# A change to a kernel

A Trainium2 kernel in raw Bass. Each change is traced through the code before it is run; then its result is given, and at the end why.

## The inputs

From the reference program:

~~~python
kernel_name = 'mk_adaln_attn_ffn_d1_seqx_r8_0cfcb1'
~~~

The reference program's inputs, by name, type and shape:

~~~text
x: float32 [8, 128, 128]
cond_1024: float32 [8, 128]
L0_cond_Wx: float32 [128, 128]
L0_cond_Wh: float32 [128, 128]
L0_cond_b: float32 [128]
L0_attn_latent_w: float32 [128, 36]
L0_attn_latent_b: float32 [36]
L0_attn_Wd_w: float32 [16, 128, 36]
L0_attn_Wd_b: float32 [16, 36]
L0_attn_out_w: float32 [576, 128]
L0_attn_out_b: float32 [128]
L0_cond2_conv_b: float32 [128]
L0_cond2_Wp: float32 [128, 128]
L0_cond2_bp: float32 [128]
L0_cond2_Ws: float32 [128, 64]
L0_cond2_bs: float32 [64]
L0_cond2_A_log: float32 [64]
L0_cond2_dt_log: float32 [64]
L0_cond2_Wo: float32 [64, 128]
L0_cond2_bo: float32 [128]
L0_ffn_Wqkv: float32 [6, 128, 3072]
L0_ffn_q_scale: float32 [6, 64]
L0_ffn_k_scale: float32 [6, 64]
L0_ffn_Wo: float32 [6, 1024, 128]
L0_ffn_ln_g: float32 [6, 128]
L0_ffn_ln_b: float32 [6, 128]
L0_ffn_W1: float32 [6, 128, 682]
L0_ffn_b1: float32 [6, 682]
L0_ffn_W2: float32 [6, 341, 128]
L0_ffn_b2: float32 [6, 128]
~~~

## The kernel

This version passes the check below. Parts that the changes do not touch are left out, as marked.

~~~python
from contextlib import ExitStack
import concourse.bass as bass
import numpy as np
from concourse import mybir
ALU = mybir.AluOpType
ACT = mybir.ActivationFunctionType
AX_X = mybir.AxisListType.X
F32 = mybir.dt.float32
BF16 = mybir.dt.bfloat16
F32R = mybir.dt.float32r
I32 = mybir.dt.int32
P = 128
NB = 8
T = 128
D = 128
MASKED = -1e30
AH, AL = 16, 36
ODD = 64
SN = 64
DEPTH, FH, FD, WIN = 6, 16, 64, 32
INNER = FH * FD
FI = 341
FI_CUTS = [(0, 128), (128, 256), (256, FI)]
HALF = FD // 2
UNITS = DEPTH * NB
PV_CUTS = [(0, 6), (6, 11), (11, 16)]
BANK = 512
TANH_CLAMP = 7.99881172180175781
SMALL_SQ = float(np.float32(0.0004) * np.float32(0.0004))
TANH_N = (-2.76076847742355e-16, 2.00018790482477e-13, -8.60467152213735e-11, 5.12229709037114e-08,
          1.48572235717979e-05, 6.37261928875436e-04, 4.89352455891786e-03)
TANH_Q = (1.19825839466702e-06, 1.18534705686654e-04, 2.26843463243900e-03, 4.89352518554385e-03)
BLOCKS = (TANH_N[0:4], TANH_N[3:7], TANH_Q)
CLEAR = ((0, 0, 0), (0, 2, 5), (0, 3, 8))
UPPER = -4096
REST_BANKS_H, REST_BANKS_X = (2, 3), (4, 6)
SUM_BANKS_X = REST_BANKS_H
OWN_BANKS = (5, 7)
Q_TERMS = 7
OFFSET = 12.0
UNROLL = 4
RING = 4
def constants():
    half = np.arange(0, FD, 2, dtype=np.float32)
# ... lines 45 to 49 left out
    scale = (base[None, :] ** power[:, None]).astype(np.float32)
# ... lines 51 to 58 left out
    return {
# ... lines 60 to 63 left out
        "masks": np.stack([np.tile(causal, (1, 4)), np.tile(window, (1, 4))], 1).astype(np.float32),
    }
def parts_of(c, mask):
    c = np.float32(c)
    upper = (c.view(np.int32) & np.int32(mask)).view(np.float32)
    return float(upper), float(c - upper)
def heads_of(tile, n, d=FD):
    return tile.rearrange("p (h d) -> p h d", d=d)
def program(nc, A, out):
    ctx = ExitStack()
    with ctx:
        def sb(name, shape, dt=F32):
            return ctx.enter_context(nc.sbuf_tensor(name, shape, dt))
        def sem(name):
            return ctx.enter_context(nc.semaphore(name))
        bank = ctx.enter_context(nc.psum_tensor("bank", [P, 8, BANK], F32))
# ... lines 80 to 120 left out
        X = sb("X", [P, NB, D])
        with nc.sbuf_tensor("diag_h", [P, 2, NB, D], F32R) as diag_h, nc.sbuf_tensor(
# ... lines 123 to 150 left out
        ss = sb("ss", [P, 4, 8])
        rs = sb("rs", [P, 4, 8])
        halfs = sb("halfs", [P, 8])
        eps = sb("eps", [P, 1])
        warm = sb("warm", [P, 2])
        qk = sb("qk", [P, 4, BANK])
        xm = sb("xm", [P, 2, D])
        xmb = sb("xmb", [P, 2, D])
        stats = sb("stats", [P, 2, 6])
        mv = sb("mv", [P, 2])
        rstd = sb("rstd", [P, 2])
        xn = sb("xn", [P, D])
        xnT = sb("xnT", [D, T])
        gate_in = sb("gate_in", [P, FI])
        gate_g = sb("gate_g", [P, FI])
        val = sb("val", [P, FI])
        hg = sb("hg", [P, FI])
        hgT = sb("hgT", [P, 3, T])
        o_fin = sb("o_fin", [P, NB, D])
        w_part = sb("w_part", [P, 2, 2, D], F32R)
        part = sb("part", [P, 2, NB])
        own_at = [0, 0]
        def own(which, *shape):
            size, at = int(np.prod(shape)), own_at[which]
            own_at[which] = at + size
            flat = bank[:, OWN_BANKS[which], at:at + size]
            if len(shape) == 1:
                return flat
            names = "abc"[:len(shape)]
            return flat.rearrange("p (%s) -> p %s" % (" ".join(names), " ".join(names)),
                                  **dict(zip(names[1:], shape[1:])))
        pre = own(0, NB)
        offset = sb("offset", [P, 2])
        offset16 = sb("offset16", [1, D + BANK], BF16)
        signs = sb("signs", [P, 2])
        f_keep = own(0, NB, 3, 4)
        f_add = sb("f_add", [P, NB, 3, 4])
# ... lines 188 to 201 left out
        h_now = sb("h_now", [P, NB])
# ... lines 203 to 212 left out
        minus_eye = qk[:, 2, 0:P]
        adds = [qkv_w[:, n, :].rearrange("p (n i c) -> p n i c", n=NB, c=3) for n in range(2)]
        bias_at = [tile[:, :, D - 1, 2] for tile in adds]
        chain = [qkv_w[:, n, :].rearrange("p (n i) -> p n i", n=NB) for n in range(2)]
        ring = nc.dram_tensor('diag_ring', (RING, P, 2, NB, D), F32, kind='Internal').ap()
# ... lines 218 to 224 left out
        pool_up = sem("pool_up")
        ones_ready = sem("ones_ready")
        xT_pe = sem("xT_pe")
        xT_sb = sem("xT_sb")
        cond_pe = sem("cond_pe")
        cond_ready = sem("cond_ready")
        bp_pe = sem("bp_pe")
        bpc_ready = sem("bpc_ready")
        rnn_const = sem("rnn_const")
        w_split = sem("w_split")
        rnn_op = sem("rnn_op")
        h_ready = sem("h_ready")
        split_h = sem("split_h")
        x_split = sem("x_split")
        guess_placed = sem("guess_placed_h")
        minus_placed = sem("minus_placed_h")
        diag_upper_h = sem("diag_upper_h")
        diag_lower_h = [sem("diag_lower_h%d" % half) for half in range(2)]
        diag_x_ready = [sem("diag_x%d" % half) for half in range(2)]
        zeros_ready = sem("zeros_ready")
        diag_x_sent = sem("diag_x_sent")
        ring_clear = sem("ring_clear")
        tri_h_first = sem("tri_h_first")
        tri_h_second = sem("tri_h_second")
        tri_x = sem("tri_x")
        x_scanned = sem("x_scanned")
        less_guess = sem("less_guess_x")
        tri_h_mid = sem("tri_h_mid")
        banks_begun = sem("banks_begun")
        sum_ready = [sem("sum_h"), sem("sum_x")]
        h_made = sem("h_made")
        h_static = sem("h_static")
        own_const = sem("own_const")
        guessed = sem("guessed_x")
        diff_ready = sem("diff_h")
        rest_ready = [sem("rest_h"), sem("rest_x")]
        rest_placed = [sem("rest_placed_h"), sem("rest_placed_x")]
# ... lines 262 to 328 left out
        val_ready = sem("val_ready")
        mul_ready = sem("mul_ready")
# ... lines 331 to 335 left out
        LAYER_LOADS = 7 * 16
        IN_CONST, IN_ATT, IN_GATE = 8 * 16, 11 * 16, 8 * 16
        block = ctx.enter_context(nc.Block())
        def slots(eng, units, stages, slot):
            def run(i):
                slot(i, i % 2, *(0 <= i - n < units for n in range(stages)), i < units - 1)
            for i in range(4):
                run(i)
            with eng.Fori(2, units // 2 - 1) as pair:
                slot(2 * pair, 0, *[True] * stages, True)
                slot(2 * pair + 1, 1, *[True] * stages, True)
            for i in range(units - 2, units + stages - 1):
                run(i)
        def value(eng, x):
            return x if isinstance(x, int) else eng.snap(x)
        def place(eng, unit):
            return value(eng, unit % NB), value(eng, unit // NB), value(eng, (unit // NB) % 2)
        def one(tile, n):
            return tile[:, n] if isinstance(n, int) else tile[:, bass.ds(n, 1)].rearrange(
                "p a n -> p (a n)")
        def column(name):
            return A[name].rearrange("(p a) -> p a", a=1)
        def over_rows(ap, n):
            return ap.rearrange("(a n) -> a n", a=1).to_broadcast([P, n])
        @block.sync
        def _(sp):
# ... lines 362 to 398 left out
                def row(name):
                    return A[name][bass.ds(layer, 1)]
# ... lines 401 to 410 left out
            def send_diagonals_x(step, slot):
                for d in range(2):
                    src = x_part[d][:, step, :] if isinstance(step, int) else x_part[d][:, bass.ds(step, 1), :].rearrange(
                        "p a n -> p (a n)")
                    dst = bass.AP(ring.tensor, (slot * P * 2 + d) * NB * D, [[2 * NB * D + 1, P], [D, NB], [1, 1]])
                    sp.dma_start(dst, src.unsqueeze(2), allow_slow_non_contiguous=True).then_inc(diag_x_sent, 16)
            def bring_diagonals_x(slot, half):
                rows = slice(4 * half, 4 * half + 4)
                sp.dma_start(diag[1][:, :, rows, :].bitcast(F32), ring[slot][:, :, rows, :]).then_inc(diag_x_ready[half], 16)
            def clear_ring(slot):
                for d in range(2):
                    sp.dma_start(ring[slot][:, d], o_fin[:]).then_inc(ring_clear, 16)
# ... lines 423 to 462 left out
        def _(pool):
# ... lines 464 to 470 left out
            pool.memset(signs[:, 0:1], 1.0)
            pool.memset(signs[:, 1:2], -1.0).then_inc(rnn_const, 1)
            pool.wait_ge(rnn_const, 1)
            for block_, series in enumerate(BLOCKS):
# ... lines 475 to 500 left out
            for layer in range(DEPTH):
                for n in range(2):
                    pool.tensor_tensor(rope_l[:, layer, 2 * n:2 * n + 2, :], rope[:, 2 * n:2 * n + 2, :],
                                       qk_scale[:, n, layer, :].unsqueeze(1).to_broadcast([P, 2, FD]), ALU.mult)
            pool.wait_ge(cond_ready, 1)
            for k in range(NB):
                pool.tensor_scalar(conv_w[:, k, :], wp[:], condT[:, k:k + 1], None, ALU.mult)
            def triangle(n, src, half, done):
                rows = slice(4 * half, 4 * half + 4)
                pool.tensor_tensor(tri[n][:, rows, :], upto[:].unsqueeze(1).to_broadcast([P, 4, D]),
                                   src[:, rows].unsqueeze(2).to_broadcast([P, 4, D]), ALU.mult).then_inc(done, 1)
            def place_sums_x(half, count):
                rows = slice(4 * half, 4 * half + 4)
                src = guess_x[:, rows, 1:]
                pool.wait_ge(guessed, count)
                pool.tensor_tensor(adds[1][:, rows, :, 1], src,
                                   offset[:, 0:1].unsqueeze(2).to_broadcast([P, 4, D]), ALU.add)
                pool.tensor_scalar(adds[1][:, rows, 0:D - 1, 2], src[:, :, 0:D - 1], -1.0, OFFSET, ALU.mult, ALU.add).then_inc(
                    sum_placed[1], 1)
            def diagonal(n, d, half, values, done):
                rows = slice(4 * half, 4 * half + 4)
                pool.tensor_tensor(diag[n][:, d, rows, :], eye[:].unsqueeze(1).to_broadcast([P, 4, D]),
                                   values.unsqueeze(2).to_broadcast([P, 4, D]), ALU.mult).then_inc(done, 1)
            def minus_h(half, count):
                rows = slice(4 * half, 4 * half + 4)
                pool.wait_ge(guess_placed, count)
                pool.tensor_tensor(adds[0][:, rows, 0:D - 1, 2], adds[0][:, rows, 0:D - 1, 1],
                                   signs[:, 1:2].unsqueeze(2).to_broadcast([P, 4, D - 1]), ALU.mult).then_inc(minus_placed, 1)
            def at_step(m):
                return xT[:, bass.ds(m, 1), :].rearrange("p a n -> p (a n)")
            pool.wait_ge(in_x, 64)
            pool.tensor_scalar(minus_eye, eye[:], -1.0, None, ALU.mult).then_inc(rnn_const, 1)
            pool.wait_ge(xT_sb, 2)
            for half in range(2):
                triangle(1, xT[:, 0, :], half, tri_x)
            place_sums_x(0, 1)
            place_sums_x(1, 2)
            for half in range(2):
                triangle(1, xT[:, 1, :], half, tri_x)
            with pool.Fori(0, T) as t:
                this, two = value(pool, t + 1), value(pool, 2 * t)
                counts = [value(pool, two + n) for n in (1, 2, 3, 4)]
                pool.wait_ge(h_static, this)
                triangle(0, h_now[:], 1, tri_h_second)
                pool.wait_ge(split_h, this)
                diagonal(0, 0, 0, part[:, 0, 0:4], diag_upper_h)
                diagonal(0, 1, 0, part[:, 1, 0:4], diag_lower_h[0])
                minus_h(0, counts[0])
                diagonal(0, 0, 1, part[:, 0, 4:8], diag_upper_h)
                pool.tensor_copy(hT[:, bass.ds(t, 1), :].rearrange("p a n -> p (a n)"), h_now[:]).then_inc(h_ready, 1)
                minus_h(1, counts[1])
                pool.wait_ge(x_scanned, this)
                place_sums_x(0, counts[2])
                place_sums_x(1, counts[3])
                for half in range(2):
                    triangle(1, at_step(value(pool, t + 2)), half, tri_x)
            pool.wait_ge(h_static, T + 1)
            pool.tensor_copy(hT[:, T, :], h_now[:]).then_inc(h_ready, 1)
            pool.wait_ge(in_att, IN_ATT)
            pool.wait_ge(xT_pe, 2)
            pool.tensor_tensor(x_tok[:], x_tok[:], outb[:].unsqueeze(1).to_broadcast([P, NB, D]),
                               ALU.add).then_inc(pool_up, 1)
            def keep(i, par, new, mid, old, ahead):
                if mid:
                    pool.wait_ge(a_x1, value(pool, i))
                    pool.tensor_copy(one(X1, value(pool, i - 1)), x1s[:, 1 - par, :]).then_inc(a_kept, 1)
            slots(pool, NB, 3, keep)
            def slot(i, par, new, score, mid, old, ahead):
                def link(ins, semaphore, count):
                    ins.then_inc(semaphore, 1)
                    pool.wait_ge(semaphore, count)
                i = value(pool, i)
                def chunk(c):
# ... lines 574 to 576 left out
                    o, c_, s_ = (r.rearrange("p (h s d) -> p h s d", s=2, d=HALF)
                                 for r in (qk[:, c, :], rot_c[:, c % 2, :], rot_s[:, c % 2, :]))
                    pool.tensor_tensor(o, c_, s_[:, :, ::-1, :], ALU.add).then_inc(rot_sum, 1)
                    heads_summed = value(pool, four + (c + 1))
                    pool.wait_ge(pool_up, 1)
# ... lines 582 to 586 left out
                    pool.tensor_tensor(heads_of(qk[:, c, :], 8), heads_of(qk[:, c, :], 8),
                                       rs[:, c, :].unsqueeze(2).to_broadcast([P, 8, FD]),
                                       ALU.mult).then_inc(qk_ready, 1)
                def norm():
                    half = place(pool, i - 2)[2]
                    pool.wait_ge(var_ready, i - 1)
                    link(pool.tensor_tensor(rstd[:, 0:1], mv[:, 1:2], eps[:], ALU.add), ln_link, i - 1)
                    pool.tensor_tensor(rstd[:, 1:2], rstd[:, 0:1], halfs[:, 0:1], ALU.pow).then_inc(rstd_ready, 1)
                    pool.tensor_tensor(xmb[:, par, :], xm[:, par, :], one(b2, half), ALU.add).then_inc(xmb_ready, 1)
                if new:
                    twelve = value(pool, 12 * i)
# ... lines 598 to 604 left out
        def _(act):
            act.wait_ge(xT_pe, 2)
            act.copy(xT[:, 0:T, 4:8].rearrange("c t b -> c b t"), heads_of(bank[:, 1, :], 4, T)).then_inc(xT_sb, 1)
            act.wait_ge(bp_pe, 1)
            act.activation(bpc[:], bank[:, 3, 0:1], ACT.Identity, bias=bp[:], scale=1.0).then_inc(bpc_ready, 1)
            def lower_h():
                for n in range(4, 8):
                    ins = act.activation(diag[0][:, 1, n, :], eye[:], ACT.Copy, scale=part[:, 1, n:n + 1])
                ins.then_inc(diag_lower_h[1], 1)
            def triangle_mid():
                for n in (2, 3):
                    ins = act.activation(tri[0][:, n, :], upto[:], ACT.Copy, scale=h_now[:, n:n + 1])
                ins.then_inc(tri_h_mid, 1)
            def take_sums_x(half, count):
                sums_ = bank[:, SUM_BANKS_X[half], :]
                act.wait_ge(sum_ready[1], count)
                act.activation(guess_x[:, 4 * half:4 * half + 4, 1:], sums_.rearrange("p (n k) -> p n k", k=D),
                               ACT.Identity, bias=offset[:, 1:2], scale=1.0).then_inc(guessed, 1)
                act.activation(bank[:, REST_BANKS_X[half], :], sums_, ACT.Identity, bias=offset[:, 0:1],
                               scale=-1.0).then_inc(less_guess, 1)
            def place_guess_h(half, count):
                act.wait_ge(sum_ready[0], count)
                act.activation(adds[0][:, 4 * half:4 * half + 4, :, 1], bank[:, half, :].rearrange("p (n k) -> p n k", k=D),
                               ACT.Identity, bias=offset[:, 0:1], scale=1.0).then_inc(guess_placed, 1)
            def place_rests_x(half, count):
                act.wait_ge(rest_ready[1], count)
                act.copy(adds[1][:, 4 * half:4 * half + 4, :, 0],
                         bank[:, REST_BANKS_X[half], :].rearrange("p (n i) -> p n i", i=D)).then_inc(rest_placed[1], 1)
            def place_rests_h(half, count):
                act.wait_ge(rest_ready[0], count)
                for m in range(2):
                    rows = slice(4 * half + 2 * m, 4 * half + 2 * m + 2)
                    act.copy(adds[0][:, rows, :, 0],
                             bank[:, REST_BANKS_H[half], 2 * m * D:2 * m * D + 2 * D].rearrange(
                                 "p (n i) -> p n i", i=D)).then_inc(rest_placed[0], 1)
            act.wait_ge(in_x, 64)
            act.wait_ge(rnn_const, 2)
            act.wait_ge(x_split, 1)
            act.wait_ge(banks_begun, 1)
            for half in range(2):
                take_sums_x(half, half + 1)
            place_rests_x(0, 1)
            place_rests_x(1, 2)
            with act.Fori(0, T) as t:
                this, two = value(act, t + 1), value(act, 2 * t)
                counts = [value(act, two + n) for n in (1, 2, 3, 4)]
                act.wait_ge(h_static, this)
                triangle_mid()
                place_guess_h(0, counts[0])
                place_guess_h(1, counts[1])
                act.wait_ge(split_h, this)
                lower_h()
                place_rests_h(0, counts[0])
                place_rests_h(1, counts[1])
                act.wait_ge(sum_placed[1], counts[1])
                act.wait_ge(rest_placed[1], counts[1])
                take_sums_x(0, counts[2])
                take_sums_x(1, counts[3])
                act.wait_ge(x_scanned, this)
                place_rests_x(0, counts[2])
                place_rests_x(1, counts[3])
            def latent(i, par, new, mid, old, ahead):
                i = value(act, i)
                four = value(act, 4 * i)
                two = value(act, 2 * i)
                def exp(n, sub):
                    act.wait_ge(a_sub, sub)
                    act.activation(prob[:, 1024 * n:1024 * n + 1024], prob[:, 1024 * n:1024 * n + 1024], ACT.Exp,
                                   scale=float(D // AH) ** -0.5).then_inc(a_exp, 1)
                def probs(c):
                    act.wait_ge(a_pT, four + (c - 3))
                    act.copy(probT[:, 4 * c:4 * c + 4, :], heads_of(bank[:, 4 + c % 2, :], 4, T)).then_inc(a_pTe, 1)
                if new:
                    act.wait_ge(a_kv, i + 1)
                    act.activation(kvT[:, par, :], bank[0:ODD + AL, 7, 0:T], ACT.Identity, bias=latb[:],
                                   scale=1.0).then_inc(a_kvT, 1)
                if mid:
                    exp(1, two)
# ... lines 683 to 696 left out
                if old:
                    b = value(act, i - 2)
                    act.wait_ge(g_proj, b + 1)
                    act.activation(one(gate_zb, b), bank[0:SN, 0, 0:T], ACT.Identity, bias=bpc[0:SN, :], scale=1.0)
                    act.activation(one(gate_u, b), bank[0:SN, 0, T:2 * T], ACT.Identity, bias=bs[:], scale=1.0)
                    act.activation(one(gate_c, b), bank[SN:2 * SN, 0, 0:T], ACT.Tanh, bias=bpc[SN:2 * SN, :],
                                   scale=1.0).then_inc(g_pre, 1)
                if mid:
                    act.wait_ge(a_zT, two - 1)
# ... lines 706 to 714 left out
            act.wait_ge(g_a, 1)
            act.activation(gate_e[:], gate_e[:], ACT.Exp, scale=-1.0).then_inc(g_a, 1)
            act.wait_ge(g_a, 2)
            act.activation(gate_e[:], gate_e[:], ACT.Ln, bias=1.0).then_inc(g_a, 1)
            def bring(unit, par):
                act.wait_ge(x_ready, unit + 1)
                act.copy(xs[:, par, :], one(X, place(act, unit)[0])).then_inc(xs_ready, 1)
            def shifted(unit, par):
                act.wait_ge(xT_ready, unit + 1)
                act.copy(xsT[0:64, par, :], bank[0:64, 4, 0:T])
                act.copy(xsT[64:128, par, 1:T], bank[64:128, 4, 0:T - 1]).then_inc(xsT_ready, 1)
            def slot(i, par, new, score, mid, old, ahead):
# ... lines 727 to 729 left out
                def square(c):
                    act.wait_ge(qkv_ready, value(act, 6 * i) + (c + 1))
                    if c >= 2 or score:
                        act.wait_ge(ss_ready, four + (c - 1))
                    act.activation(sq[:, c % 2, :], bank[:, c % 2, :], ACT.Square).then_inc(sq_ready, 1)
                def values(c):
                    act.wait_ge(qkv_ready, value(act, 6 * i) + (c + 5))
                    if mid:
                        act.wait_ge(pv_ready, 3 * i - 3)
                    act.copy(v_aug[:, par, 8 * c:8 * c + 8, 0:FD], heads_of(bank[:, c, :], 8)).then_inc(v_ready, 1)
                def exp(n, sub):
                    act.wait_ge(s_sub, sub)
                    act.activation(prob[:, 1024 * n:1024 * n + 1024], prob[:, 1024 * n:1024 * n + 1024], ACT.Exp,
                                   scale=8.0).then_inc(s_exp, 1)
                def probs(c):
                    act.wait_ge(pT_ready, four + (c - 7))
                    act.copy(probT[:, 4 * c:4 * c + 4, :], heads_of(bank[:, 4 + c % 2, :], 4, T)).then_inc(pT_copied, 1)
                def turned(c):
                    act.wait_ge(qkT_ready, four + (c - 3))
                    dst = (qT, kT)[c % 2]
                    h = 4 * (c // 2)
                    act.copy(dst[:, h:h + 4, :], heads_of(bank[:, 4 + c % 2, :], 4, T)).then_inc(qkT_copied, 1)
# ... lines 752 to 758 left out
                if old:
                    layer = place(act, i - 3)[1]
                    act.wait_ge(xnT_ready, i - 2)
                    act.activation(xnT[:], bank[:, 6, 0:T], ACT.Identity, scale=ln_g[:, bass.ds(layer, 1)],
                                   bias=ln_b[:, bass.ds(layer, 1)]).then_inc(xnT_copied, 1)
                if mid:
                    probs(0)
# ... lines 766 to 783 left out
                if old:
                    act.wait_ge(gate_ready, i - 2)
                    act.activation(gate_g[:], gate_in[:], ACT.Gelu).then_inc(gelu_ready, 1)
                if ahead:
                    bring(i + 1, 1 - par)
# ... lines 789 to 792 left out
                if old:
                    act.wait_ge(hgT_ready, i - 2)
                    act.copy(hgT[:, 0:2, :], heads_of(bank[:, 7, 0:2 * T], 2, T))
                    act.copy(hgT[0:FI - 256, 2, :], bank[0:FI - 256, 7, 2 * T:3 * T]).then_inc(hgT_copied, 1)
                if ahead:
                    shifted(i + 1, 1 - par)
# ... lines 799 to 808 left out
        def _(dve):
# ... lines 810 to 828 left out
            def step(ins):
                count[0] += 1
                ins.then_inc(rnn_op, 1)
                return count[0]
            def after(n):
                dve.wait_ge(rnn_op, n)
            def upper(dst, src):
                return step(dve.tensor_scalar(dst.bitcast(I32), src.bitcast(I32), UPPER, None, ALU.bitwise_and))
            def tt(dst, a, b, op):
                return step(dve.tensor_tensor(dst, a, b, op))
            def open_step(this):
                dve.wait_ge(h_made, this)
                dve.tensor_copy(h_now[:], h_own).then_inc(h_static, 1)
                dve.tensor_tensor(tri[0][:, 0:2, :], upto[:].unsqueeze(1).to_broadcast([P, 2, D]),
                                  h_own[:, 0:2].unsqueeze(2).to_broadcast([P, 2, D]), ALU.mult).then_inc(tri_h_first, 1)
                n_u = upper(part[:, 0, :], h_own)
                after(n_u)
                dve.tensor_tensor(part[:, 1, :], h_own, part[:, 0, :], ALU.subtract).then_inc(split_h, 1)
            def difference_h(half, count):
                sums_ = bank[:, half, :].rearrange("p (n k) -> p n k", k=D)
                dst = bank[:, REST_BANKS_H[half], :].rearrange("p (n k) -> p n k", k=D)
                placed = adds[0][:, 4 * half:4 * half + 4, :, 1]
                dve.wait_ge(guess_placed, count)
                dve.tensor_scalar(dst[:, :, 0:1], sums_[:, :, 0:1], -1.0, OFFSET, ALU.mult, ALU.add)
                dve.scalar_tensor_tensor(out=dst[:, :, 1:], in0=sums_[:, :, 0:D - 1], scalar=-OFFSET, in1=placed[:, :, 1:],
                                         op0=ALU.add, op1=ALU.subtract).then_inc(diff_ready, 1)
            def fold(n, a, b):
                return dve.tensor_reduce((pre, bias_at[0])[n][:, a:b], chain[n][:, a:b, :], AX_X, ALU.add)
            def placed_x(halves):
                dve.wait_ge(rest_placed[1], halves)
                dve.wait_ge(sum_placed[1], halves)
            def products(dst, a, b):
                return tt(dst, a.unsqueeze(3).to_broadcast([P, a.shape[1], 2, 2]),
                          b.unsqueeze(2).to_broadcast([P, a.shape[1], 2, 2]), ALU.mult)
            def tanh():
# ... lines 864 to 913 left out
                n_t = step(dve.tensor_tensor_scan(
                    fix_trace[:].rearrange("p n a k -> p (n a k)"), fix_keep.rearrange("p n a k -> p (n a k)"),
                    fix_add.rearrange("p n a k -> p (n a k)"), 0.0, ALU.mult, ALU.add))
                n_l = tt(quot_part[:, :, 1], nq, quot_part[:, :, 0], ALU.subtract)
                n_b = tt(q0_big, q0, big, ALU.mult)
# ... lines 919 to 921 left out
                after(n_b)
                tt(q_seq[:, :, Q_TERMS - 1], q0_big, small_x, ALU.add)
                after(n_t)
                tt(q_seq[:, :, 0], clamped, fix_trace[:, :, 1, 8], ALU.mult)
                after(tt(q_seq[:, :, 5], nq, fix_trace[:, :, 2, 9], ALU.mult))
                dve.tensor_tensor_scan(
                    q_trace.rearrange("p n k -> p (n k)"), q_keep.rearrange("p n k -> p (n k)"),
                    q_seq[:].rearrange("p n k -> p (n k)"), 0.0, ALU.mult, ALU.add).then_inc(h_made, 1)
            dve.wait_ge(rnn_const, 2)
            dve.wait_ge(in_x, 64)
# ... lines 932 to 938 left out
            after(upper(x_part[0], xT[:, 0:T, :]))
            dve.tensor_tensor(x_part[1], xT[:, 0:T, :], x_part[0], ALU.subtract).then_inc(x_split, 1)
            dve.tensor_copy(bias_at[1], rnn_b[:].to_broadcast([P, NB])).then_inc(x_split, 1)
            open_step(1)
            with dve.Fori(0, T // UNROLL) as turn:
                count[0] = 0
                dve.sem_clear(rnn_op)
                for u in range(UNROLL):
                    t = UNROLL * turn + u
                    this, two = value(dve, t + 1), value(dve, 2 * t)
                    counts = [value(dve, two + n) for n in (1, 2, 3, 4)]
                    quarters = [value(dve, 4 * t + n) for n in (1, 2, 3, 4)]
                    def placed_h(m):
                        dve.wait_ge(rest_placed[0], quarters[m])
                        if m % 2 == 0:
                            dve.wait_ge(minus_placed, counts[m // 2])
                    placed_x(counts[0])
                    n_x = step(fold(1, 0, 4))
                    for half in range(2):
                        difference_h(half, counts[half])
                    placed_x(counts[1])
                    fold(1, 4, 8).then_inc(x_scanned, 1)
                    after(n_x)
                    for m in range(4):
                        placed_h(m)
                        if m == 2:
                            dve.wait_ge(x_scanned, this)
                        n_h = step(fold(0, 2 * m, 2 * m + 2))
                    after(n_h)
                    tanh()
                    open_step(value(dve, t + 2))
            def maxima(n, ready, done_max, done_sub, count):
                scores = bank[:, 2:4, :].rearrange("p a (h t) -> p (a h) t", t=T)
                dve.wait_ge(ready, count + 1)
                dve.tensor_reduce(mx[:, n, :], scores, AX_X, ALU.max).then_inc(done_max, 1)
                dve.wait_ge(done_max, count + 1)
                dve.tensor_tensor(prob[:, 1024 * n:1024 * n + 1024].rearrange("p (h t) -> p h t", t=T), scores,
                                  mx[:, n, :].unsqueeze(2).to_broadcast([P, 8, T]), ALU.subtract).then_inc(done_sub, 1)
            def latent(i, par, new, mid, old, ahead):
                i = value(dve, i)
                if new:
                    for c in (0, 1):
                        dve.wait_ge(a_q, 2 * i + (c + 1))
                        dve.tensor_tensor(qT[0:ODD + AL, 4 * c:4 * c + 4, :], heads_of(bank[0:ODD + AL, c, :], 4, T),
                                          wdb[:, 4 * c:4 * c + 4].unsqueeze(2).to_broadcast([ODD + AL, 4, T]),
                                          ALU.add).then_inc(a_qT, 1)
                    maxima(0, a_s, a_mx, a_sub, 2 * i)
                if mid:
                    for c in (0, 1):
# ... lines 988 to 992 left out
                        dve.tensor_tensor(att[:, 8 * c * AL:8 * (c + 1) * AL].rearrange("p (h d) -> p h d", d=AL),
                                          y[:, :, 0:AL], rd.unsqueeze(2).to_broadcast([P, 8, AL]),
                                          ALU.mult).then_inc(a_norm, 1)
                if new:
                    maxima(1, a_s, a_mx, a_sub, 2 * i + 1)
                if mid:
                    j = value(dve, i - 1)
                    dve.wait_ge(a_o, i)
                    if not (isinstance(i, int) and i < 3):
                        dve.wait_ge(a_kept, i - 2)
                    dve.tensor_tensor(x1s[:, 1 - par, :], bank[:, 6, 0:D], one(x_tok, j), ALU.add).then_inc(a_x1, 1)
            dve.wait_ge(in_att, IN_ATT)
            dve.wait_ge(pool_up, 3)
            slots(dve, NB, 3, latent)
            last = [0]
            def link(ins):
                last[0] += 1
                ins.then_inc(g_v, 1)
                dve.wait_ge(g_v, last[0])
# ... lines 1012 to 1026 left out
            for c in (0, 1):
                dve.wait_ge(g_out, c + 1)
                dve.tensor_tensor(X[:, 4 * c:4 * c + 4, :], heads_of(bank[:, c, :], 4, D),
                                  bo2[:].unsqueeze(1).to_broadcast([P, 4, D]), ALU.add).then_inc(x_ready, NB // 2)
            def slot(i, par, new, score, mid, old, ahead):
                i = value(dve, i)
# ... lines 1033 to 1036 left out
                def rotate(c):
                    head = heads_of(bank[:, c % 2, :], 8)
                    dve.wait_ge(sq_ready, four + (c + 1))
                    if c >= 2 or score:
                        dve.wait_ge(rot_sum, twelve + (3 * c - 5))
                    for n, dst in ((0, rot_c), (1, rot_s)):
                        table = rope_l[:, bass.ds(layer, 1), 2 * (c % 2) + n, :]
                        ins = dve.tensor_tensor(heads_of(dst[:, c % 2, :], 8), head, table.to_broadcast([P, 8, FD]),
                                                ALU.mult)
                    ins.then_inc(rot_ready, 1)
                    dve.tensor_reduce(ss[:, c, :], heads_of(sq[:, c % 2, :], 8), AX_X, ALU.add).then_inc(ss_ready, 1)
                def normalise(c):
                    a, b = PV_CUTS[c]
                    o = bank[:, 6 + c % 2, 0:(b - a) * (FD + 1)].rearrange("p (h d) -> p h d", d=FD + 1)
                    rd = rden[:, a:b]
                    three = 3 * i + (c - 5)
                    dve.wait_ge(pv_ready, three)
                    dve.reciprocal(rd, o[:, :, FD]).then_inc(pv_den, 1)
                    dve.wait_ge(pv_den, three)
                    dve.tensor_tensor(heads_of(att[:, a * FD:b * FD], b - a), o[:, :, 0:FD],
                                      rd.unsqueeze(2).to_broadcast([P, b - a, FD]), ALU.mult).then_inc(att_ready, 1)
                if mid:
                    maxima(1, s_ready, s_max, s_sub, 2 * i - 3)
# ... lines 1060 to 1064 left out
                if new:
                    rotate(2)
                if mid:
                    normalise(0)
                    normalise(1)
                    normalise(2)
                if new:
                    rotate(3)
                if old:
                    batch_k, _, half_k = place(dve, i - 3)
                    bias = one(b1, half_k)
                    count = value(dve, 2 * i - 5)
                    dve.wait_ge(hg_ready, count)
                    dve.tensor_tensor(gate_in[:], bank[:, 7, 0:FI], bias[:, FI:2 * FI], ALU.add).then_inc(gate_ready, 1)
                    dve.wait_ge(hg_ready, count + 1)
                    dve.tensor_tensor(val[:], bank[:, 6, 0:FI], bias[:, 0:FI], ALU.add).then_inc(val_ready, 1)
                if old:
                    dve.wait_ge(val_ready, i - 2)
                    dve.wait_ge(gelu_ready, i - 2)
                    dve.tensor_tensor(hg[:], val[:], gate_g[:], ALU.mult).then_inc(mul_ready, 1)
                if mid:
                    mine = xm[:, par, :]
                    dve.wait_ge(o_ready, i - 1)
                    dve.tensor_tensor(mine, bank[:, 6, 0:D], one(X, place(dve, i - 2)[0]), ALU.add).then_inc(xm_ready, 1)
                    dve.wait_ge(sh_ready, i - 1)
                    dve.bn_stats(stats[:, 0, :], mine[:, 0:64])
                    dve.bn_stats(stats[:, 1, :], bank[:, 6, 0:64]).then_inc(st_link, 1)
                    both = value(dve, i - 1)
                    dve.wait_ge(ones_ready, 1)
                    dve.wait_ge(st_link, both)
                    dve.bn_aggr(mv[:], stats[:].rearrange("p a n -> p (a n)")).then_inc(var_ready, 1)
                if old:
                    dve.wait_ge(y_ready, i - 2)
                    dve.wait_ge(xmb_ready, i - 2)
                    dve.tensor_tensor(one(X, batch_k), bank[:, 7, 0:D], xmb[:, 1 - par, :], ALU.add).then_inc(x_ready, 1)
                if mid:
                    dve.wait_ge(rstd_ready, i - 1)
# ... lines 1102 to 1106 left out
            dve.wait_ge(x_ready, NB + UNITS)
            dve.tensor_tensor(o_fin[:], X[:], X1[:], ALU.add).then_inc(fin_ready, 1)
        @block.tensor
        def _(pe):
# ... lines 1111 to 1118 left out
            def times(dst, n, w, d, a, b):
                return pe.matmul(dst, w_part[:, n, w], diag[n][:, d, a:b, :].rearrange("p n k -> p (n k)"),
                                 start=False, stop=True, skip_group_check=True)
            def sums_x(half, count):
                pe.wait_ge(tri_x, count)
                pe.matmul(bank[:, SUM_BANKS_X[half], :], wx[:], tri[1][:, 4 * half:4 * half + 4, :].rearrange("p n k -> p (n k)"),
                          start=True, stop=True).then_inc(sum_ready[1], 1)
            def offset_h():
                for half in range(2):
                    pe.matmul(bank[:, half, :], offset16[:, 0:D], offset16[:, D:], start=True, stop=True,
                              skip_group_check=True)
            def sums_h(half, a, b):
                return pe.matmul(bank[:, half, (a - 4 * half) * D:(b - 4 * half) * D], wh[:],
                                 tri[0][:, a:b, :].rearrange("p n k -> p (n k)"), start=False, stop=True,
                                 skip_group_check=True)
            def rests_x(half, count, landed):
                a, b = 4 * half, 4 * half + 4
                at = bank[:, REST_BANKS_X[half], :]
                rows = at.rearrange("p (n k) -> p n k", k=D)
                pe.wait_ge(guessed, count)
                pe.wait_ge(less_guess, count)
                pe.matmul(rows, eye[:], guess_x[:, a:b, 0:D], start=False, stop=True, skip_group_check=True)
                pe.wait_ge(diag_x_ready[half], landed)
                for d in range(2):
                    for w in range(2):
                        ins = times(at, 1, w, d, a, b)
                ins.then_inc(rest_ready[1], 1)
# ... lines 1146 to 1156 left out
            rests_x(1, 2, 16)
            offset_h()
            with pe.Fori(0, T) as t:
                this, two = value(pe, t + 1), value(pe, 2 * t)
                counts = [value(pe, two + n) for n in (1, 2, 3, 4)]
                landed = value(pe, 16 * t + 32)
                quarters = [value(pe, 4 * t + n) for n in (2, 4)]
                pe.wait_ge(tri_h_first, this)
                sums_h(0, 0, 2)
                pe.wait_ge(tri_h_mid, this)
                sums_h(0, 2, 4).then_inc(sum_ready[0], 1)
                pe.wait_ge(tri_h_second, this)
                sums_h(1, 4, 8).then_inc(sum_ready[0], 1)
                for half in range(2):
                    pe.wait_ge(diff_ready, counts[half])
                    for d, made, count in ((0, diag_upper_h, counts[half]), (1, diag_lower_h[half], this)):
                        pe.wait_ge(made, count)
                        for w in range(2):
                            ins = times(bank[:, REST_BANKS_H[half], :], 0, w, d, 4 * half, 4 * half + 4)
                    ins.then_inc(rest_ready[0], 1)
                for half in range(2):
                    pe.wait_ge(rest_placed[0], quarters[half])
                    sums_x(half, counts[2 + half])
                pe.wait_ge(guess_placed, counts[1])
                offset_h()
                for half in range(2):
                    rests_x(half, counts[2 + half], landed)
            def transposed(dst, src, cols, n, done):
                for m in range(n):
                    ins = pe.transpose(dst[:, m * T:(m + 1) * T], src[:, cols + m * P:cols + (m + 1) * P], eye[:])
                ins.then_inc(done, 1)
            def prob_block(h):
                return 1024 * (h // 8) + 512 * (h % 2) + P * (h % 8 // 2)
            def probs_transposed(c, done):
                for m in range(4):
                    at = prob_block(4 * c + m)
                    ins = pe.transpose(bank[:, 4 + c % 2, m * T:(m + 1) * T], prob[:, at:at + P], eye[:])
                ins.then_inc(done, 1)
            def mask(which):
                for bnk in (2, 3):
                    pe.matmul(bank[:, bnk, :], eye16[:], masks[:, which, :], start=True, stop=True)
            def scores(n, q, k, width, done):
                for m in range(4):
                    for odd in (0, 1):
                        rows = slice(64 * odd, 64 * odd + width)
                        ins = pe.matmul(bank[:, 2 + odd, m * T:(m + 1) * T], q[rows, 4 * n + m, :], k(rows, 4 * n + m),
                                        start=False, stop=True, skip_group_check=True)
                ins.then_inc(done, 1)
            def latent(i, par, new, mid, old, ahead):
                later = not isinstance(i, int) or i >= 3
                i = value(pe, i)
                four = value(pe, 4 * i)
                two = value(pe, 2 * i)
                def probs(c):
                    pe.wait_ge(a_exp, two + (c // 2 - 1))
                    if c >= 2:
                        pe.wait_ge(a_pTe, four + (c - 5))
                    elif old:
                        pe.wait_ge(a_zTe, two + (c - 3))
                    probs_transposed(c, a_pT)
                def all_scores(n):
                    if n == 1 or mid:
                        pe.wait_ge(a_sub, two + n)
                    mask(0)
                    pe.wait_ge(a_qT, two + (n + 1))
                    scores(n, qT, lambda rows, m: kvT[rows, par, :], AL, a_s)
                if new:
                    hb = hT[:, 1:, bass.ds(i, 1)].rearrange("c t a -> c (t a)")
# ... lines 1225 to 1300 left out
            def turn(unit, par):
                pe.wait_ge(xs_ready, unit + 1)
                pe.transpose(bank[:, 4, 0:T], xs[:, par, :], eye[:]).then_inc(xT_ready, 1)
            def slot(i, par, new, score, mid, old, ahead):
# ... lines 1305 to 1313 left out
                def project(c):
                    at = (0, INNER, BANK, INNER + BANK, 2 * INNER, 2 * INNER + BANK)[c]
                    if c >= 2:
                        pe.wait_ge(rot_ready, four + (c - 1))
                    elif score:
                        pe.wait_ge(v_ready, two + (c - 1))
                    pe.matmul(bank[:, c % 2, :], xsT[:, par, :], w[:, at:at + BANK], start=True,
                              stop=True).then_inc(qkv_ready, 1)
                def probs(c):
                    if c % 2 == 0:
                        pe.wait_ge(s_exp, two + (c // 2 - 3))
                    if score:
                        pe.wait_ge(qkT_copied, four + (c - 3))
                    elif c < 2:
                        pe.wait_ge(attT_copied, two + (c - 5))
                    else:
                        pe.wait_ge(pT_copied, four + (c - 9))
                    probs_transposed(c, pT_ready)
                def turn_qk(c):
                    pe.wait_ge(qk_ready, four + (c - 3))
                    if c < 2 and old:
                        pe.wait_ge(attT_copied, two + (c - 5))
                    elif c >= 2 and mid:
                        pe.wait_ge(pT_copied, four + (c - 9))
                    elif c >= 2 or mid:
                        pe.wait_ge(qkT_copied, four + (c - 5))
                    transposed(bank[:, 4 + c % 2, :], qk[:, c, :], 0, 4, qkT_ready)
                def masked(n):
                    if n == 1 or mid:
                        pe.wait_ge(s_sub, two + (n - 2))
                    mask(1)
                def all_scores(n):
                    pe.wait_ge(qkT_copied, four + (2 * n - 2))
                    scores(n, qT, lambda rows, m: kT[rows, m, :], FD, s_ready)
                def values(c):
                    a, b = PV_CUTS[c]
# ... lines 1350 to 1362 left out
                def widen():
                    pe.wait_ge(xnT_copied, i - 2)
                    for c in (0, 1):
                        if mid:
                            pe.wait_ge(att_ready, 3 * i + (c - 4))
                        elif c == 0:
                            pe.wait_ge(x_ready, i + 5)
                        pe.matmul(bank[:, 7 - c, 0:FI], xnT[:], w1_k[:, (1 - c) * FI:(2 - c) * FI],
                                  start=True, stop=True).then_inc(hg_ready, 1)
                def turn_att(c):
                    pe.wait_ge(att_ready, 3 * i - 3)
                    pe.wait_ge(pT_copied, four + (c - 5))
                    transposed(bank[:, 4 + c, :], att, 512 * c, 4, attT_ready)
                def attention_out():
                    wo_j = o_w[:, bass.ds(place(pe, i - 2)[2], 1)]
                    pe.wait_ge(attT_copied, two - 2)
                    if old:
                        pe.wait_ge(val_ready, i - 2)
                    for m in range(8):
                        ins = pe.matmul(bank[:, 6, 0:D], attT[:, m, :], wo_j[:, :, m, :].rearrange("p a n -> p (a n)"),
                                        start=(m == 0), stop=(m == 7))
                    ins.then_inc(o_ready, 1)
                def turn_hidden():
                    pe.wait_ge(mul_ready, i - 2)
                    for m, (a, b) in enumerate(FI_CUTS):
                        ins = pe.transpose(bank[0:b - a, 7, m * T:(m + 1) * T], hg[:, a:b], eye[:])
                    ins.then_inc(hgT_ready, 1)
                def narrow():
                    pe.wait_ge(hgT_copied, i - 2)
                    for m, (a, b) in enumerate(FI_CUTS):
                        ins = pe.matmul(bank[:, 7, 0:D], hgT[0:b - a, m, :],
                                        w2_k[0:b - a, :, m, :].rearrange("p a n -> p (a n)"),
                                        start=(m == 0), stop=(m == 2))
                    ins.then_inc(y_ready, 1)
# ... lines 1397 to 1458 left out
_INS = ["x", "cond_1024", "L0_cond_Wx", "L0_cond_Wh", "L0_cond_b", "L0_attn_latent_w", "L0_attn_latent_b",
# ... lines 1460 to 1463 left out
_OUT = ((NB, T, D), "float32")
def kernel(**inputs):
# ... lines 1466 to 1471 left out
    for name, a in given.items():
        arrays[f"in_{name}"] = a
        aps[name] = nc.dram_tensor(f"in_{name}", a.shape, mybir.dt.from_np(a.dtype), kind="ExternalInput").ap()
    out = nc.dram_tensor("out_0", _OUT[0], F32, kind="ExternalOutput").ap()
# ... lines 1476 to 1478 left out
~~~

## The check

Each version is built for the chip and then run in the instruction-level simulator with its race detector on. The run must end, and the outputs must be finite and agree with the reference within bounds. A version can fail by a data race, a semaphore race, a deadlock, NaN or inf, wrong values, a read of memory that it has not written, or a refusal by the build. The simulator fills memory that was never written with NaN and refuses most reads of bytes that still belong to an earlier tile.

## Change 1, to the kernel above

~~~diff
--- before.py
+++ after.py
@@ -163,7 +163,6 @@
         xnT = sb("xnT", [D, T])
         gate_in = sb("gate_in", [P, FI])
         gate_g = sb("gate_g", [P, FI])
-        val = sb("val", [P, FI])
         hg = sb("hg", [P, FI])
         hgT = sb("hgT", [P, 3, T])
         o_fin = sb("o_fin", [P, NB, D])
@@ -237,7 +236,7 @@
         split_h = sem("split_h")
         x_split = sem("x_split")
         guess_placed = sem("guess_placed_h")
-        minus_placed = sem("minus_placed_h")
+        minus_placed = [sem("minus_placed_h%d" % half) for half in range(2)]
         diag_upper_h = sem("diag_upper_h")
         diag_lower_h = [sem("diag_lower_h%d" % half) for half in range(2)]
         diag_x_ready = [sem("diag_x%d" % half) for half in range(2)]
@@ -521,11 +520,10 @@
                 rows = slice(4 * half, 4 * half + 4)
                 pool.tensor_tensor(diag[n][:, d, rows, :], eye[:].unsqueeze(1).to_broadcast([P, 4, D]),
                                    values.unsqueeze(2).to_broadcast([P, 4, D]), ALU.mult).then_inc(done, 1)
-            def minus_h(half, count):
-                rows = slice(4 * half, 4 * half + 4)
+            def minus_h(count):
                 pool.wait_ge(guess_placed, count)
-                pool.tensor_tensor(adds[0][:, rows, 0:D - 1, 2], adds[0][:, rows, 0:D - 1, 1],
-                                   signs[:, 1:2].unsqueeze(2).to_broadcast([P, 4, D - 1]), ALU.mult).then_inc(minus_placed, 1)
+                pool.tensor_tensor(adds[0][:, 0:4, 0:D - 1, 2], adds[0][:, 0:4, 0:D - 1, 1],
+                                   signs[:, 1:2].unsqueeze(2).to_broadcast([P, 4, D - 1]), ALU.mult).then_inc(minus_placed[0], 1)
             def at_step(m):
                 return xT[:, bass.ds(m, 1), :].rearrange("p a n -> p (a n)")
             pool.wait_ge(in_x, 64)
@@ -545,15 +543,16 @@
                 pool.wait_ge(split_h, this)
                 diagonal(0, 0, 0, part[:, 0, 0:4], diag_upper_h)
                 diagonal(0, 1, 0, part[:, 1, 0:4], diag_lower_h[0])
-                minus_h(0, counts[0])
                 diagonal(0, 0, 1, part[:, 0, 4:8], diag_upper_h)
                 pool.tensor_copy(hT[:, bass.ds(t, 1), :].rearrange("p a n -> p (a n)"), h_now[:]).then_inc(h_ready, 1)
-                minus_h(1, counts[1])
+                minus_h(counts[0])
+                later = at_step(value(pool, t + 2))
+                for half in range(2):
+                    pool.wait_ge(sum_ready[1], counts[2 + half])
+                    triangle(1, later, half, tri_x)
                 pool.wait_ge(x_scanned, this)
                 place_sums_x(0, counts[2])
                 place_sums_x(1, counts[3])
-                for half in range(2):
-                    triangle(1, at_step(value(pool, t + 2)), half, tri_x)
             pool.wait_ge(h_static, T + 1)
             pool.tensor_copy(hT[:, T, :], h_now[:]).then_inc(h_ready, 1)
             pool.wait_ge(in_att, IN_ATT)
@@ -626,6 +625,11 @@
                 act.wait_ge(sum_ready[0], count)
                 act.activation(adds[0][:, 4 * half:4 * half + 4, :, 1], bank[:, half, :].rearrange("p (n k) -> p n k", k=D),
                                ACT.Identity, bias=offset[:, 0:1], scale=1.0).then_inc(guess_placed, 1)
+            def place_minus_h(count):
+                act.wait_ge(diff_ready, count)
+                act.activation(adds[0][:, 4:8, 0:D - 1, 2],
+                               bank[:, 1, :].rearrange("p (n k) -> p n k", k=D)[:, :, 0:D - 1], ACT.Identity,
+                               bias=offset[:, 1:2], scale=-1.0).then_inc(minus_placed[1], 1)
             def place_rests_x(half, count):
                 act.wait_ge(rest_ready[1], count)
                 act.copy(adds[1][:, 4 * half:4 * half + 4, :, 0],
@@ -655,6 +659,7 @@
                 act.wait_ge(split_h, this)
                 lower_h()
                 place_rests_h(0, counts[0])
+                place_minus_h(counts[1])
                 place_rests_h(1, counts[1])
                 act.wait_ge(sum_placed[1], counts[1])
                 act.wait_ge(rest_placed[1], counts[1])
@@ -951,7 +956,7 @@
                     def placed_h(m):
                         dve.wait_ge(rest_placed[0], quarters[m])
                         if m % 2 == 0:
-                            dve.wait_ge(minus_placed, counts[m // 2])
+                            dve.wait_ge(minus_placed[m // 2], this)
                     placed_x(counts[0])
                     n_x = step(fold(1, 0, 4))
                     for half in range(2):
@@ -1077,11 +1082,11 @@
                     dve.wait_ge(hg_ready, count)
                     dve.tensor_tensor(gate_in[:], bank[:, 7, 0:FI], bias[:, FI:2 * FI], ALU.add).then_inc(gate_ready, 1)
                     dve.wait_ge(hg_ready, count + 1)
-                    dve.tensor_tensor(val[:], bank[:, 6, 0:FI], bias[:, 0:FI], ALU.add).then_inc(val_ready, 1)
+                    dve.tensor_tensor(bank[:, 6, 0:FI], bank[:, 6, 0:FI], bias[:, 0:FI], ALU.add).then_inc(val_ready, 1)
                 if old:
                     dve.wait_ge(val_ready, i - 2)
                     dve.wait_ge(gelu_ready, i - 2)
-                    dve.tensor_tensor(hg[:], val[:], gate_g[:], ALU.mult).then_inc(mul_ready, 1)
+                    dve.tensor_tensor(hg[:], bank[:, 6, 0:FI], gate_g[:], ALU.mult).then_inc(mul_ready, 1)
                 if mid:
                     mine = xm[:, par, :]
                     dve.wait_ge(o_ready, i - 1)
@@ -1177,10 +1182,10 @@
                 for half in range(2):
                     pe.wait_ge(rest_placed[0], quarters[half])
                     sums_x(half, counts[2 + half])
-                pe.wait_ge(guess_placed, counts[1])
-                offset_h()
                 for half in range(2):
                     rests_x(half, counts[2 + half], landed)
+                pe.wait_ge(minus_placed[1], this)
+                offset_h()
             def transposed(dst, src, cols, n, done):
                 for m in range(n):
                     ins = pe.transpose(dst[:, m * T:(m + 1) * T], src[:, cols + m * P:cols + (m + 1) * P], eye[:])
@@ -1377,7 +1382,7 @@
                     wo_j = o_w[:, bass.ds(place(pe, i - 2)[2], 1)]
                     pe.wait_ge(attT_copied, two - 2)
                     if old:
-                        pe.wait_ge(val_ready, i - 2)
+                        pe.wait_ge(mul_ready, i - 2)
                     for m in range(8):
                         ins = pe.matmul(bank[:, 6, 0:D], attT[:, m, :], wo_j[:, :, m, :].rearrange("p a n -> p (a n)"),
                                         start=(m == 0), stop=(m == 7))
~~~

### Trace

1. The hunks, in order.
 - The SBUF tensor `val` is removed.
 - `minus_placed` becomes two semaphores, `minus_placed_h0` and `minus_placed_h1`.
 - Pool `minus_h(count)` covers only rows 0:4 of `adds[0]` column 2 and increments `minus_placed[0]`.
 - The Pool loop moves `minus_h` after the `hT` copy. The `tri[1]` triangles now come before `place_sums_x`, each behind `sum_ready[1]`.
 - Act gains `place_minus_h`: it reads bank 1, writes `adds[0][:, 4:8, 0:127, 2]`, and runs between the two `place_rests_h` calls.
 - DVE `placed_h` waits on `minus_placed[m // 2]` at `this`.
 - DVE writes the value half back into bank 6 in place, and `hg` reads bank 6.
 - PE moves `offset_h` (banks 0 and 1) after `rests_x`, behind `minus_placed[1]`.
 - PE `attention_out` waits on `mul_ready` in place of `val_ready`.

2. Values of `place_minus_h`. Bank 1 holds S + 12 (from `offset_h` plus `sums_h`). `place_guess_h` writes S + 12 + `offset[:, 0:1]`. The fill of `offset` is left out, but `take_sums_x` uses column 0 with scale -1 and column 1 with scale 1, while `place_sums_x` adds column 0 back to `guess_x` and forms -guess + OFFSET. For h, `difference_h` uses `scalar=-OFFSET` on sums and `-1.0, OFFSET` on the first element. With the bank holding a = S + c, the first rest is OFFSET - a and the later ones are a[k-1] - OFFSET - placed[k]. Telescoping requires placed[k] plus the previous minus. The old minus was -placed[k], where placed = a + offset0. The new minus is -a + offset1.

3. Is -a + offset1 equal to -(a + offset0)? It is if offset1 = -offset0. In `take_sums_x`, guess = s + offset1 and rest starts as -s + offset0; `rests_x` then adds `guess_x` shifted, and the placed sum is guess + offset0. For the rounding trick, offset0 = 12 and offset1 = -12 give placed ≈ s rounded to a coarse grid, and rest = 12 - s + guess[k-1], consistent with `OFFSET` in the `-1.0, OFFSET` minus. So opposite signs fit every printed use. Rounding: fl(-a - 12) is exactly -fl(a + 12), because rounding to nearest is symmetric, and ScalarE's affine is one fused multiply-add with a single rounding, as the Trainium skill states. The same engine makes `placed`, so the minus is bit-equal to the old one.

4. Is bank 1 still S + 12 when Act reads it? The next writer is `offset_h`, now behind `pe.wait_ge(minus_placed[1], this)`, with one increment per trip: 1 at t = 0, 64 at t = 63, 128 at t = 127. The last `sums_h(1, 4, 8)` comes before `sum_ready[0]`, awaited by `place_guess_h(1, counts[1])`. Bank 0's readers are `place_guess_h(0)` and `difference_h(0)`. Act completed the first before `guess_placed`, and `diff_ready` counts[0] was awaited by PE itself. DVE's read of bank 1 is covered by `diff_ready` counts[1], also awaited by PE.

5. Bank conflicts on bank 1. DVE `difference_h(1)` reads it; Act waits `diff_ready` >= counts[1], its increment sitting on the second instruction. The first `tensor_scalar` runs earlier on DVE, which the Trainium skill describes as a strict FIFO queue with pipeline flush between ops. PE `offset_h` comes after. Act reads banks 2 and 3 in `place_rests_h`, behind `rest_ready`. Closed.

6. Reuse of `adds[0]` column 2, rows 4:8. DVE `fold(0, 4:6)` reads it at m = 2 behind `minus_placed[1]` >= this. On the next trip Act overwrites it after `diff_ready`, and before that after `h_static` this, which comes from `open_step` after `after(n_h)`. The fold reads are done. The range 0:D-1 leaves `bias_at[0]` at index 127 alone; `fold` writes `bias_at[0]`, a different element. Closed.

7. `minus_h` for rows 0:4 waits `guess_placed` counts[0] (1, 3, 255). Act's `place_guess_h(0)` fills it. Moving it after `diag_upper_h` makes no cycle: the diagonals wait only on `split_h`, and DVE's `diff_ready` does not need them.

8. Pool triangles: `tri[1]` at t = 0 for x step 2, waiting `sum_ready[1]` >= counts[2] = 3. What increments it? PE `sums_x(0, 3)` needs `tri_x` >= 3 and `rest_placed[0]` >= 2. Pool's prologue supplies `tri_x` 4, so steps 0 and 1 are ahead. Was the prologue's overwrite safe? `place_sums_x(0,1)` and `(1,2)` waited on `guessed` 1 and 2, which follow the sums. In the loop, `sum_ready[1]` 3 shows that half 0's matmul has finished reading `tri[1]` rows 0:4; 4 shows rows 4:8. The overwrite gives `tri_x` 5 and 6 for trip 1. At t = 127, sums 257 and 258 are met with `tri_x` 257 and 258 from trip 126. The index t + 2 = 129 reached xT before as well; its allocation is left out, but the access is unchanged.

9. Does that earlier wait close a cycle? PE reaches `sums_x` after `rest_placed[0]` quarters, from Act's `place_rests_h`, which need `rest_ready` from PE, diagonals from Pool (issued before), and `diff_ready` from DVE.
 - Act sits at `place_minus_h` waiting `diff_ready` counts[1], which needs `guess_placed`.
 - DVE issues `difference_h` after `placed_x(counts[0])`, that is `sum_placed[1]` and `rest_placed[1]` from the previous trip.
 - Pool `minus_h` needs `guess_placed`.
 No cycle at t = 0 or at a middle trip. Act's later wait, `sum_placed[1]` counts[1], was met earlier too.

10. `sums_x` writes banks 2 and 3 with `rest_placed[0]` quarters 2 and 4. Act emits two increments per half, so half 0 gives 2 and half 1 gives 4. `take_sums_x` on Act then reads banks 2 and 3, writing banks 4 and 6. Unchanged by moving `offset_h`. `rests_x` needs `guessed`, `less_guess` and `diag_x_ready`. Does the ring sender depend on PE's `offset_h`? Its lines are left out, and `offset_h` increments nothing. The next `sums_h` follows it on PE in program order, which the skill says holds for matmuls.

11. `place_sums_x` on Pool after `x_scanned`, still in place, so `adds[1]` is not overwritten early. Its `guessed` reads are unchanged. But `guess_x` is rewritten by Act only after `sum_placed[1]` counts[1]. Closed.

12. FFN: bank 6, [P, 341] fp32, 1364 bytes, in one bank. `hg_ready` count + 1 shows `widen` c = 1 (bank 7 - 1 = 6) done. The `tensor_tensor` takes one PSUM and one SBUF input, output fp32 PSUM: legal. `hg` reads bank 6 after `val_ready` i - 2 on DVE, so the same-engine read waits. PE writes bank 6 next in `attention_out`, now behind `mul_ready` i - 2, the increment of the reader.

13. Other bank 6 writers between `val_ready` and `mul_ready`? Act's printed accesses in the slot to bank 6 are the `xnT` copy, before `widen`. PE `values(c)` writes banks 6 and 7 for `PV_CUTS`, and DVE `normalise` reads them before this block; `widen` c = 1 waits `att_ready` 3i - 3, so all three are normalised. `turn_hidden` writes bank 7 behind `mul_ready` already. The shift matmul to bank 6 (`sh_ready`) must follow `xm_ready`; its lines are left out.

14. Cycle in the FFN: `mul_ready` needs `gelu_ready`, hence `gate_ready`, which DVE gives before `val_ready`. Act reaches Gelu after `probs`, `turned` and similar work, partly left out. DVE's `hg` precedes its `o_ready` wait, so DVE does not wait on `attention_out` for `mul_ready`. Act's Gelu must not wait on something PE issues after `attention_out`: `bring(i+1)` and `shifted` follow it. `turn_att` precedes, as `attT_copied` shows. For i without `mid` (drain), `hg` still runs under `old`.

15. With `old` false the wait is skipped; bank 6 then holds no value. At i = 3, `mul_ready` >= 1; at the last mid-unit i = 49, >= 47, one increment per `old` slot from i = 3. Matches. No remaining `val[:]` appears in the printed lines.

16. Forecast: no fault was found. The riskiest new access is Act's read of bank 1 late in the trip, closed by `pe.wait_ge(minus_placed[1], this)` before `offset_h`. The in-place bank 6 value is closed by `pe.wait_ge(mul_ready, i - 2)`. The residual risk lies in the left-out slot order and the values of `offset`. The version is expected to pass.

Verdict before the run: it passes the check (chance of passing: 82 in 100).

### Result

The version passed the check. It also gave the right result on a Trainium2 chip.

## Why change 1 passed

A near version failed with a data race:

~~~text
RaceCondition: Single-core race (core 0)
WRITE(h_now) without proper synchronization with prior op READ(h_now) which is Pool instruction #94, but this WRITE is only synchronized with Pool instructions through #93.
Prior Instruction I-417 :  PL TensorCopy out=[dt.float32@hT_set:R[Pool_tmp_422][[1032, 128], [1, 8]]] in=[dt.float32@h_now_set:[[8, 128], [1, 8]]]  update:S[h_ready]++1
Current Instruction I-2015 : DVE TensorCopy wait:S[h_made]>=R[DVE_tmp_2012] out=[dt.float32@h_now_set:[[8, 128], [1, 8]]] in=[dt.float32@bank_set+2782:[[4096, 128], [7, 8]]]  update:S[h_static]++1
~~~

From that version to this one:

~~~diff
--- before.py
+++ after.py
@@ -545,6 +545,6 @@
                 diagonal(0, 1, 0, part[:, 1, 0:4], diag_lower_h[0])
                 diagonal(0, 0, 1, part[:, 0, 4:8], diag_upper_h)
+                pool.tensor_copy(hT[:, bass.ds(t, 1), :].rearrange("p a n -> p (a n)"), h_now[:]).then_inc(h_ready, 1)
                 minus_h(counts[0])
-                pool.tensor_copy(hT[:, bass.ds(t, 1), :].rearrange("p a n -> p (a n)"), h_now[:]).then_inc(h_ready, 1)
                 later = at_step(value(pool, t + 2))
                 for half in range(2):
~~~

The easiest place to break was the Pool read of `h_now`. The `hT` copy reads it, and DVE overwrites it in `open_step`: `dve.tensor_copy(h_now[:], h_own)`. That write waits only on `h_made` directly, so DVE must already have learnt that the copy finished. It learns this through `dve.wait_ge(minus_placed[m // 2], this)`. At m = 0 that semaphore is incremented by Pool's `minus_h(counts[0])`. At m = 2 it is now incremented by Act's `place_minus_h`, which waits on nothing that follows Pool's copy.

Before the change, `minus_h(1, counts[1])` followed the copy, so the second wait covered it. The passing version instead puts the copy before the one remaining `minus_h`. Each Q7 core takes its next instruction after finishing its share of the last, as the Trainium skill says, so completion of `minus_h` on all cores implies the copy is done.

The near version had the copy after `minus_h`. Its message names this pair: the Pool copy reading `h_now` is #94, and the DVE write "is only synchronized with Pool instructions through #93", the place just before it, where `minus_h` stands. The deciding rule, that a wait covers only what precedes its increment on the queue, comes from the message and the code. The order swap is the whole difference.

The trace in hindsight. The forecast was right, but its reasons miss the riskiest place. Step 3 is false in its values: `place_sums_x` places guess + offset0 and forms the minus as -guess + OFFSET, and these cancel only if offset0 = -12 and so offset1 = 12, the reverse of what the step says. Its conclusion stands, because it needs only that the two are opposite and that rounding is symmetric. Steps 4 and 12 close the bank 1 and bank 6 reuse soundly. Step 7 treats the moved `minus_h` only as a possible cycle and never asks which wait still covers the `hT` copy's read of `h_now`; step 16 therefore names bank 1 as the riskiest access. Step 3 rests on the unprinted fill of `offset`, step 13 on the unprinted `sh_ready` lines, and step 14 on unprinted Act lines. The simulator and chip passes support the opposite signs of the two `offset` columns and the slot order for this input.

To carry over. When an increment moves from one engine to another, list every earlier access on the old engine that the wait also covered, and find the increment that covers each one now.
